# A change to a kernel

A Trainium2 kernel in raw Bass. Each change is traced through the code before it is run; then its result is given, and at the end why.

## The kernel

This version passes the check below.

~~~python
import concourse.bass as bass
import numpy as np
from concourse import mybir
from contextlib import ExitStack
P = 128
BATCH = 2048
TILES = BATCH // P
D = 128
TABLES = 26
SLOTS = TABLES + 1
PAD = 32
NG = SLOTS - 1
HALF = SLOTS // 2
PAIRS = SLOTS * (SLOTS - 1) // 2
N1, N2 = 512, 256
C1 = N1 // P
PARTS = 2
GATHERED = 16
HOT = TABLES - GATHERED
FOUR = 4
BLOCKS = P // PAD
TILE_COLUMNS = BLOCKS * GATHERED // FOUR
BOTTOM_SLOT = GATHERED
ROWS = 128
RING = 5
TURNED = 2
SHARING = 2
KEPT = 17
STAGES = 5
ONEHOTS = 6
BOTTOMS = 6
PIECE_MAX = 4
BITE = 2
GROUPS_PER_BANK = 16
CHUNKS = [min(P, PAIRS - P * c) for c in range(-(-PAIRS // P))]
TAKEN = [8, 9, 9, 10, 9, 10, 9]
GROUPS = len(TAKEN)
STARTS = [sum(TAKEN[:n]) for n in range(GROUPS + 1)]
GROUP_OF = [n for n in range(GROUPS) for _ in range(TAKEN[n])]
WIDE = PAD * max(TAKEN)
UNITS = BLOCKS * TILES
LAST = UNITS - 2 * BLOCKS
THIRD = 2
FIRST = [HOT * n for n in range(GROUPS + 1)]
ORDER = [list(range(HOT)) if n < 2 else list(range(HOT))[::-1] for n in range(GROUPS)]
LOOKUPS = [(n, u) for n in range(GROUPS) for u in ORDER[n]]
LEAD = 5
HEAD_TURNS = {2: 0, 4: 1, 5: 2, 7: 3, 8: 4}
TURN_FROM, TURN_TO = 12, UNITS - BLOCKS
BY_DMA = list(range(TURN_FROM, TURN_TO))
DIRECT = [n for n in range(UNITS) if n not in BY_DMA]
NTH = {n: k for order in (DIRECT, BY_DMA) for k, n in enumerate(order)}
JOBS = [(2 * m, 2 * m + 1) for m in range(TILES // 2 - 1)] + [(TILES - 2,), (TILES - 1,)]
JOB_OF = {t: (g, tiles.index(t)) for g, tiles in enumerate(JOBS) for t in tiles}
def fold_rows(k):
    ends = [0] + [-(-(HALF + P * (c + 1)) // NG) for c in range(len(CHUNKS) - 1)] + [HALF + 1]
    return ends[k], ends[k + 1]
def pieces(chunks, most):
    return list(range(0, chunks, most)) + [chunks]
def kept(begin, end):
    out = []
    while begin < end:
        stop = min(end, (begin // KEPT + 1) * KEPT)
        out.append((begin, stop, slice(begin % KEPT, begin % KEPT + stop - begin)))
        begin = stop
    return out
def pick(rows):
    order = sorted(range(TABLES), key=lambda f: (rows[f], f))
    return order[:HOT], sorted(order[HOT:])
def features(hot, gathered):
    return [1 + f for f in gathered] + [0] + [1 + f for f in hot]
def pair_row(a, b):
    f, g = min(a, b), max(a, b)
    return f * SLOTS - f * (f + 1) // 2 + g - f - 1
def folded_pairs():
    out = []
    for e in range(HALF, HALF + PAIRS):
        r, c = e // NG, e % NG
        if c >= HALF - r:
            out.append((HALF - r, c + 1))
        else:
            out.append((HALF + r, HALF + 1 + r + c))
    return out
def build(nc, table, rows_in, hot_ids, hot_tables, bottom_t, w1, b1, w2, row_vecs, out):
    fp32, fp32r, i16, i32 = mybir.dt.float32, mybir.dt.float32r, mybir.dt.int16, mybir.dt.int32
    ALU = mybir.AluOpType
    ACT = mybir.ActivationFunctionType
    HC = [t.shape[1] // D for t in hot_tables]
    HC_MAX = max(HC)
    PIECE = [pieces(c, PIECE_MAX) for c in HC]
    BITES = [pieces(c, BITE) for c in HC]
    FIRST_PIECE = [sum(len(p) - 1 for p in PIECE[:u]) for u in range(HOT + 1)]
    PIECE_OF = [(u, h) for u in range(HOT) for h in range(len(PIECE[u]) - 1)]
    ASKED = [(i, u, h) for i, (n, u) in enumerate(LOOKUPS) for h in range(len(BITES[u]) - 1)]
    FIRST_ASKED = [sum(1 for i, u, h in ASKED if LOOKUPS[i][0] < n) for n in range(GROUPS)]
    ASKED_AT = {(i, h): p for p, (i, u, h) in enumerate(ASKED)}
    PRODUCTS = [[PARTS * sum(HC[u] for u in order[:k]) for k in range(len(order) + 1)] for order in ORDER]
    with ExitStack() as ctx:
        def sb(name, shape, dt=fp32):
            return ctx.enter_context(nc.sbuf_tensor(name, shape, dt))
        def ps(name, shape, dt=fp32):
            return ctx.enter_context(nc.psum_tensor(name, shape, dt))
        def sem(name):
            return ctx.enter_context(nc.semaphore(name))
        ident = sb("ident", [P, P])
        rows_sb = sb("rows_sb", [P, (TILES + 1) * TILE_COLUMNS], i32)
        idx = rows_sb[:, TILE_COLUMNS:(TILES + 1) * TILE_COLUMNS]
        X = sb("X", [P, RING, BLOCKS, D])
        planes = sb("planes", [P, TURNED, BLOCKS, 2, D], i16)
        turned = sb("turned", [P, TURNED, 2 * BLOCKS, P], i16)
        XT = sb("XT", [P, KEPT, PAD, SLOTS])
        ids_wide = sb("ids_wide", [ROWS, HOT, WIDE], i16)
        row_number = sb("row_number", [P, HC_MAX], i16)
        row_value = sb("row_value", [P, HC_MAX])
        minus_number = sb("minus_number", [P, HC_MAX], i16)
        minus_value = sb("minus_value", [P, HC_MAX])
        stage_sb = sb("stage_sb", [ROWS, STAGES * PIECE_MAX * D])
        stage = [stage_sb[:, PIECE_MAX * D * s:PIECE_MAX * D * (s + 1)] for s in range(STAGES)]
        tab = [sb(f"tab{u}", [ROWS, PARTS, HC[u] * D], fp32r) for u in range(HOT)]
        onehot = [sb(f"onehot{s}", [ROWS, BITE, WIDE], fp32r) for s in range(ONEHOTS)]
        bottomT = sb("bottomT", [P, BOTTOMS, P])
        Z = sb("Z", [P, NG, PAD])
        folded = sb("folded", [P, HALF + 1, NG])
        fill_mask = sb("fill_mask", [P, HALF - 1, HALF - 1])
        w1_sb = sb("w1_sb", [P, len(CHUNKS) + 1, N1])
        w2_sb = sb("w2_sb", [P, C1, N2])
        b1_sb = sb("b1_sb", [P, C1])
        vec_sb = sb("vec_sb", [P, 2, N2])
        h1T = stage_sb[:, 0:C1 * 2 * P].rearrange("p (c s) -> p c s", c=C1)
        zt_at = [C1 * 2 * P + len(CHUNKS) * 2 * P * s for s in range(3)]
        ZT = [stage_sb[:, zt_at[s]:zt_at[s + 1]].rearrange("p (c t s) -> p c t s", t=2, s=P) for s in range(2)]
        h2 = sb("h2", [P, N2])
        y = sb("y", [P, TILES])
        distance = turned[:].rearrange("p s k r -> p (s k r)").bitcast(fp32)[:, 0:WIDE]
        xt_ps = ps("xt_ps", [P, 512])
        gram_ps = ps("gram_ps", [P, 2, 512])
        hot_ps = [ps(f"hot_ps{b}", [P, 512]) for b in range(2)]
        zt_ps = ps("zt_ps", [P, 512])
        h2_ps = ps("h2_ps", [P, 512])
        h1_ps = ps("h1_ps", [P, 512])
        rows_head_in = sem("rows_head_in")
        rows_loaded = sem("rows_loaded")
        idx_head_ready = sem("idx_head_ready")
        idx_ready = sem("idx_ready")
        gathered = [sem(f"gathered{g}") for g in range(RING)]
        ids_first_in = sem("ids_first_in")
        ids_low_in = sem("ids_low_in")
        ids_high_in = sem("ids_high_in")
        stage_in = [sem(f"stage_in{s}") for s in range(STAGES)]
        bottom_in = [sem(f"bottom_in{s}") for s in range(BOTTOMS // 2)]
        w1_in = sem("w1_in")
        w2_in = sem("w2_in")
        b1_in = sem("b1_in")
        vecs_in = sem("vecs_in")
        ident_zero = sem("ident_zero")
        ident_ready = sem("ident_ready")
        mask_ones = sem("mask_ones")
        mask_ready = sem("mask_ready")
        rows_counted = sem("rows_counted")
        row_values = sem("row_values")
        minus_counted = sem("minus_counted")
        minus_values = sem("minus_values")
        distance_ready = sem("distance_ready")
        onehot_shared = sem("onehot_shared")
        pads_zero = sem("pads_zero")
        zt_pads_zero = sem("zt_pads_zero")
        part0 = sem("part0")
        part1 = sem("part1")
        onehot_ready = sem("onehot_ready")
        piece_used = sem("piece_used")
        hot_full = sem("hot_full")
        hot_placed = sem("hot_placed")
        bottom_placed = sem("bottom_placed")
        planes_ready = sem("planes_ready")
        xt_full = sem("xt_full")
        turned_in = [sem(f"turned_in{s}") for s in range(TURNED)]
        xt_moved = sem("xt_moved")
        gram_full = sem("gram_full")
        z_ready = sem("z_ready")
        last_copied = sem("last_copied")
        last_folded = sem("last_folded")
        last_turned = sem("last_turned")
        last_moved = sem("last_moved")
        folded_high = sem("folded_high")
        folded_all = sem("folded_all")
        zt_full = sem("zt_full")
        zt_moved = sem("zt_moved")
        h1_full = sem("h1_full")
        h1_moved = sem("h1_moved")
        h2_full = sem("h2_full")
        h2_moved = sem("h2_moved")
        prod_done = sem("prod_done")
        y_out = sem("y_out")
        block = ctx.enter_context(nc.Block())
        def wait(eng, s, value):
            if value > 0:
                eng.wait_ge(s, value)
        def hot_bank(i):
            if i < FIRST[THIRD]:
                return hot_ps[i % 2]
            return (hot_ps[0], hot_ps[1], xt_ps)[(i - FIRST[THIRD]) % 3]
        def width(n):
            return PAD * TAKEN[n]
        def last_bank(c):
            return (zt_ps, gram_ps[:, 0, :], gram_ps[:, 1, :])[c]
        def h1_bank(g, c):
            if g < len(JOBS) - 1:
                return h1_ps[:, 2 * P * (c % 2):2 * P * (c % 2) + P * len(JOBS[g])]
            return (h1_ps, hot_ps[0], hot_ps[1], xt_ps)[c][:, 0:P]
        def slice_of(b):
            n = GROUP_OF[b] + 1
            if n == GROUPS:
                return n, 0, 0
            at = b - STARTS[n - 1]
            return n, PRODUCTS[n][-1] * at // TAKEN[n - 1], PRODUCTS[n][-1] * (at + 1) // TAKEN[n - 1]
        def ended(b):
            n, low, high = slice_of(b)
            return [FIRST[n] + k for k in range(HOT) if low < PRODUCTS[n % GROUPS][k + 1] <= high]
        def placed_in(b):
            early = STARTS[GROUP_OF[b] + 2] - KEPT if GROUP_OF[b] + 2 <= GROUPS else 0
            if b < early:
                return []
            if b == early:
                return [i for k in range(STARTS[GROUP_OF[b]], b + 1) for i in ended(k)]
            return ended(b)
        def pieces_ended(b):
            n, low, high = slice_of(b)
            return [ASKED_AT[FIRST[n] + k, h] for k, u in enumerate(ORDER[n % GROUPS]) for h in range(len(BITES[u]) - 1)
                    if low < PRODUCTS[n % GROUPS][k] + PARTS * BITES[u][h + 1] <= high]
        def is_shared(p):
            i, u, h = ASKED[p]
            return LOOKUPS[i][0] < SHARING and h == 1 and i > 0
        def shared_until(p):
            return sum(1 for k in range(p) if is_shared(k))
        def is_last(p):
            i, u, h = ASKED[p]
            return h == len(BITES[u]) - 2
        def asked_of(q):
            u, k = PIECE_OF[q]
            return [ASKED_AT[u, h] for h in range(len(BITES[u]) - 1) if PIECE[u][k] <= BITES[u][h] < PIECE[u][k + 1]]
        def wait_bottom(eng, t):
            eng.wait_ge(bottom_in[t // 2 % 3], 16 * (t // BOTTOMS + 1))
        @block.sync
        def _(sp):
            LOW = HOT // 2
            def turn(n):
                k = NTH[n]
                if k == 0:
                    sp.wait_ge(onehot_shared, shared_until(len(ASKED)))
                sp.wait_ge(planes_ready, k + 1)
                if k >= TURNED:
                    sp.wait_ge(xt_moved, BY_DMA[k - TURNED] + 1)
                sp.dma_start_transpose(turned[:, k % TURNED, :, :], planes[:, k % TURNED, :, :, :].rearrange("p k h d -> p (k h d)")
                                       ).then_inc(turned_in[k % TURNED], 16)
            def load_low_ids(n):
                sp.wait_ge(onehot_ready, ASKED_AT[FIRST[n - 1] + LOW, 0])
                if n <= SHARING:
                    sp.wait_ge(onehot_shared, shared_until(ASKED_AT[FIRST[n - 1] + LOW, 0]))
                sp.dma_start(ids_wide[:, 0:LOW, 0:width(n)],
                             hot_ids[n:n + 1, 0:LOW, 0:width(n)].to_broadcast([ROWS, LOW, width(n)])
                             ).then_inc(ids_low_in, 16)
            def load_high_ids(n):
                wait(sp, onehot_ready, ASKED_AT[FIRST[n], 0])
                if 0 < n <= SHARING:
                    sp.wait_ge(onehot_shared, shared_until(ASKED_AT[FIRST[n], 0]))
                sp.dma_start(ids_wide[:, LOW:HOT, 0:width(n)],
                             hot_ids[n:n + 1, LOW:HOT, 0:width(n)].to_broadcast([ROWS, HOT - LOW, width(n)])
                             ).then_inc(ids_high_in, 16)
            def load_piece(q):
                u, h = PIECE_OF[q]
                begin, end = PIECE[u][h], PIECE[u][h + 1]
                wait(sp, part1, q - STAGES + 1)
                sp.dma_start(stage[q % STAGES][:, 0:D * (end - begin)], hot_tables[u][:, D * begin:D * end]
                             ).then_inc(stage_in[q % STAGES], 16)
            def load_bottom(k):
                slot = k % (BOTTOMS // 2)
                if k >= BOTTOMS // 2:
                    sp.wait_ge(h1_full, C1 * (k - BOTTOMS // 2 + 1))
                    sp.wait_ge(bottom_placed, 2 * (k - BOTTOMS // 2 + 1))
                sp.dma_start(bottomT[:, 2 * slot:2 * slot + 2, :], bottom_t[:, 2 * k:2 * k + 2, :]
                             ).then_inc(bottom_in[slot], 16)
            sp.dma_start(rows_sb[:, 0:2 * TILE_COLUMNS], rows_in[:, 0:2 * TILE_COLUMNS]).then_inc(rows_head_in, 16)
            for q in range(STAGES):
                load_piece(q)
            sp.dma_start(rows_sb[:, 2 * TILE_COLUMNS:], rows_in[:, 2 * TILE_COLUMNS:]).then_inc(rows_loaded, 16)
            load_high_ids(0)
            for q in range(STAGES, FIRST_PIECE[HOT]):
                load_piece(q)
            sp.dma_start(b1_sb[:], b1).then_inc(b1_in, 16)
            load_bottom(0)
            load_low_ids(1)
            load_high_ids(1)
            load_bottom(1)
            load_bottom(2)
            sp.dma_start(w1_sb[:], w1).then_inc(w1_in, 16)
            sp.dma_start(w2_sb[:], w2).then_inc(w2_in, 16)
            sp.dma_start(vec_sb[:], row_vecs.to_broadcast([P, 2, N2])).then_inc(vecs_in, 16)
            for b in range(min(STARTS[1], TURN_FROM - LEAD), LAST):
                n = GROUP_OF[b]
                if b == STARTS[n] and n + 1 < GROUPS:
                    load_low_ids(n + 1)
                if b + LEAD in BY_DMA:
                    turn(b + LEAD)
                if b == STARTS[n] + 2 and n + 1 < GROUPS:
                    load_high_ids(n + 1)
                k = b // (2 * BLOCKS) + 1
                if b % (2 * BLOCKS) == 3 and BOTTOMS // 2 <= k < TILES // 2:
                    load_bottom(k)
            sp.wait_ge(prod_done, TILES)
            sp.dma_start(out, y[:]).then_inc(y_out, 16)
            sp.wait_ge(y_out, 16)
        @block.gpsimd
        def _(pool):
            pool.memset(ident[:], 0.0).then_inc(ident_zero, 1)
            pool.wait_ge(ident_zero, 1)
            pool.affine_select(out=ident[:], in_=ident[:], compare_op=ALU.not_equal, fill=1.0, base=0,
                               pattern=[[-1, P]], channel_multiplier=1).then_inc(ident_ready, 1)
            pool.iota(row_number[:], pattern=[[ROWS, HC_MAX]], base=0, channel_multiplier=1
                      ).then_inc(rows_counted, 1)
            pool.iota(minus_number[:], pattern=[[-ROWS, HC_MAX]], base=0, channel_multiplier=-1
                      ).then_inc(minus_counted, 1)
            pool.memset(fill_mask[:], 1.0).then_inc(mask_ones, 1)
            pool.wait_ge(mask_ones, 1)
            pool.affine_select(out=fill_mask[:], in_=fill_mask[:], compare_op=ALU.is_ge, fill=0.0,
                               base=HALF - 2, pattern=[[-1, HALF - 1], [-1, HALF - 1]], channel_multiplier=0
                               ).then_inc(mask_ready, 1)
            pool.wait_ge(idx_head_ready, 1)
            for n in range(UNITS):
                if n == BLOCKS:
                    pool.wait_ge(idx_ready, 1)
                before = n - RING
                if before >= 0 and before in BY_DMA:
                    pool.wait_ge(planes_ready, NTH[before] + 1)
                elif before >= 0:
                    pool.wait_ge(xt_full, NTH[before] + 1)
                for k in range(FOUR):
                    column = FOUR * n + k
                    pool.indirect_dma_start(X[:, n % RING, k, :], None, table,
                                            bass.IndirectOffsetOnAxis(idx[:, column:column + 1], 0)
                                            ).then_inc(gathered[n % RING], 16)
        @block.tensor
        def _(pe):
            def transposes(n):
                if n not in DIRECT:
                    return
                pe.wait_ge(gathered[n % RING], 16 * FOUR * (n // RING + 1))
                if NTH[n] > 0:
                    pe.wait_ge(xt_moved, DIRECT[NTH[n] - 1] + 1)
                for k in range(FOUR):
                    mm = pe.transpose(xt_ps[:, P * k:P * (k + 1)], X[:, n % RING, k, :], ident[:])
                mm.then_inc(xt_full, 1)
            def gram(b, count=1):
                t, j = b // BLOCKS, b % BLOCKS
                n = GROUP_OF[b + count - 1]
                if b == 0:
                    pe.wait_ge(pads_zero, 1)
                pe.wait_ge(xt_moved, b + count)
                if STARTS[n] in range(b, b + count):
                    pe.wait_ge(hot_placed, FIRST[n + 1])
                if j == 0:
                    pe.wait_ge(bottom_placed, t + 1)
                    wait(pe, z_ready, t)
                for pos in range(PAD * j, PAD * (j + count)):
                    group, q = pos // 4, pos % 4
                    at = NG * (group % GROUPS_PER_BANK)
                    sample = XT[:, (BLOCKS * t + pos // PAD) % KEPT, pos % PAD, :]
                    mm = pe.matmul(gram_ps[PAD * q:PAD * q + SLOTS, group // GROUPS_PER_BANK, at:at + NG],
                                   sample, sample[:, 1:SLOTS], start=True, stop=True)
                mm.then_inc(gram_full, count)
            def lookups(n, begin, end):
                for at in range(begin, end):
                    k = sum(1 for p in PRODUCTS[n][1:] if p <= at)
                    i, u = FIRST[n] + k, ORDER[n][k]
                    c, part = (at - PRODUCTS[n][k]) // PARTS, (at - PRODUCTS[n][k]) % PARTS
                    if at == PRODUCTS[n][k]:
                        wait(pe, hot_placed, i - (1 if i < FIRST[THIRD] + 2 else 2))
                    h = sum(1 for begin in BITES[u][1:] if begin <= c)
                    p = ASKED_AT[i, h]
                    if part == 0 and c == BITES[u][h]:
                        if n == 0 and c in PIECE[u]:
                            pe.wait_ge(part0, FIRST_PIECE[u] + PIECE[u].index(c) + 1)
                            pe.wait_ge(part1, FIRST_PIECE[u] + PIECE[u].index(c) + 1)
                        pe.wait_ge(onehot_ready, p + 1)
                        if is_shared(p):
                            pe.wait_ge(onehot_shared, shared_until(p + 1))
                    mm = pe.matmul(hot_bank(i)[:, 0:width(n)], tab[u][:, part, D * c:D * (c + 1)],
                                   onehot[p % ONEHOTS][:, c - BITES[u][h], 0:width(n)],
                                   start=(c == 0 and part == 0), stop=(c == HC[u] - 1 and part == PARTS - 1))
                    if at + 1 == PRODUCTS[n][k + 1]:
                        mm.then_inc(hot_full, 1)
                    elif part == PARTS - 1 and c + 1 == BITES[u][h + 1]:
                        mm.then_inc(piece_used, 1)
            def z_transposes(t):
                if t == 0:
                    pe.wait_ge(zt_pads_zero, 1)
                pe.wait_ge(folded_all, t + 1)
                wait(pe, zt_moved, t)
                pairs = folded[:].rearrange("p r c -> p (r c)")[:, HALF:HALF + PAIRS]
                for c, k in enumerate(CHUNKS):
                    mm = pe.transpose(zt_ps[0:k, P * c:P * (c + 1)], pairs[:, P * c:P * c + k], ident[:])
                mm.then_inc(zt_full, 1)
            def layer1(g, c):
                tiles = JOBS[g]
                count = len(tiles)
                if c == 0:
                    if g == 0:
                        pe.wait_ge(w1_in, 16)
                    pe.wait_ge(zt_moved, tiles[-1] + 1)
                    wait_bottom(pe, tiles[0])
                if c % 2 == 0:
                    wait(pe, h1_moved, C1 * g + c)
                bottom = tiles[0] % BOTTOMS
                pe.matmul(h1_bank(g, c), w1_sb[:, len(CHUNKS), P * c:P * (c + 1)],
                          bottomT[:, bottom:bottom + count, :], start=True, stop=False)
                for j, k in enumerate(CHUNKS):
                    mm = pe.matmul(h1_bank(g, c), w1_sb[0:k, j, P * c:P * (c + 1)],
                                   ZT[g % 2][0:k, j, 0:count, :], start=False, stop=(j == len(CHUNKS) - 1))
                mm.then_inc(h1_full, 1)
            def bottoms_last(begin, end):
                g = len(JOBS) - 1
                wait_bottom(pe, TILES - 1)
                pe.wait_ge(h1_moved, C1 * g)
                pe.wait_ge(hot_placed, len(LOOKUPS))
                if end == C1:
                    pe.wait_ge(xt_moved, UNITS)
                for c in range(begin, end):
                    pe.matmul(h1_bank(g, c), w1_sb[:, len(CHUNKS), P * c:P * (c + 1)],
                              bottomT[:, (TILES - 1) % BOTTOMS, :], start=True, stop=False)
            def z_transpose_last(c):
                k = CHUNKS[c]
                pe.wait_ge(last_folded, c + 1)
                if c == 0:
                    pe.wait_ge(zt_moved, TILES - 1)
                pairs = folded[:].rearrange("p r c -> p (r c)")[:, HALF:HALF + PAIRS]
                pe.transpose(last_bank(c)[0:k, 0:P], pairs[:, P * c:P * c + k], ident[:]).then_inc(last_turned, 1)
            def layer1_last(c, j):
                g = len(JOBS) - 1
                k = CHUNKS[j]
                if c == 0:
                    pe.wait_ge(last_moved, j + 1)
                mm = pe.matmul(h1_bank(g, c), w1_sb[0:k, j, P * c:P * (c + 1)], ZT[g % 2][0:k, j, 0, :],
                               start=False, stop=(j == len(CHUNKS) - 1))
                if j == len(CHUNKS) - 1:
                    mm.then_inc(h1_full, 1)
            def layer2(t, begin=0, end=C1):
                g = JOB_OF[t][0]
                if t == 0:
                    pe.wait_ge(w2_in, 16)
                if begin == 0:
                    wait(pe, h2_moved, t)
                for c in range(begin, end):
                    pe.wait_ge(h1_moved, C1 * g + c + 1)
                    mm = pe.matmul(h2_ps[:, 0:N2], h1T[:, c, P * (t % 2):P * (t % 2 + 1)], w2_sb[:, c, :],
                                   start=(c == 0), stop=(c == C1 - 1))
                if end == C1:
                    mm.then_inc(h2_full, 1)
            def mlp(t, j):
                g = t // 2 - 1
                if j == 1 and t > 0:
                    z_transposes(t - 1)
                if g >= 0:
                    if t % 2 == 0 and j >= 2:
                        layer1(g, j - 2)
                    if t % 2 == 1 and j < 2:
                        layer1(g, j + 2)
                    if t % 2 == 1 and j >= 2:
                        layer2(2 * g + j - 2)
            def half_tile(b):
                t, j = b // BLOCKS, b % BLOCKS
                lookups(*slice_of(b))
                if b + LEAD < TURN_FROM:
                    transposes(b + LEAD)
                lookups(*slice_of(b + 1))
                gram(b, 2)
                mlp(t, j)
                mlp(t, j + 1)
                if b + 1 + LEAD < TURN_FROM:
                    transposes(b + 1 + LEAD)
            def last_blocks():
                b, t = LAST, TILES - 2
                pe.wait_ge(hot_placed, 1 + max(i for i in range(len(LOOKUPS)) if hot_bank(i) is xt_ps))
                gram(b, 2)
                z_transposes(t - 1)
                transposes(b + 4)
                layer1(len(JOBS) - 3, 0)
                layer1(len(JOBS) - 3, 1)
                gram(b + 2, 2)
                transposes(b + 5)
                layer1(len(JOBS) - 3, 2)
                layer1(len(JOBS) - 3, 3)
                layer2(t - 2)
                layer2(t - 1)
                b, t = LAST + BLOCKS, TILES - 1
                gram(b)
                z_transposes(t - 1)
                transposes(b + 2)
                layer1(len(JOBS) - 2, 0)
                layer1(len(JOBS) - 2, 1)
                gram(b + 1)
                layer1(len(JOBS) - 2, 2)
                layer1(len(JOBS) - 2, 3)
                transposes(b + 3)
                gram(b + 2)
                bottoms_last(0, C1 - 1)
                gram(b + 3)
                layer2(t - 1, 0, C1 - 1)
                z_transpose_last(0)
                layer2(t - 1, C1 - 1, C1)
                z_transpose_last(1)
                bottoms_last(C1 - 1, C1)
                for c in range(C1):
                    layer1_last(c, 0)
                z_transpose_last(2)
                for c in range(C1):
                    for j in range(1, len(CHUNKS)):
                        layer1_last(c, j)
                layer2(t)
            pe.wait_ge(ident_ready, 1)
            for u in range(HOT):
                lookups(0, PRODUCTS[0][u], PRODUCTS[0][u + 1])
                if u in HEAD_TURNS:
                    transposes(HEAD_TURNS[u])
            for b in range(0, LAST, 2):
                half_tile(b)
            last_blocks()
        def move_direct(eng, copy, b):
            eng.wait_ge(xt_full, NTH[b] + 1)
            wait(eng, gram_full, b - KEPT + 1)
            copy(XT[:, b % KEPT, :, 0:GATHERED].rearrange("d s (k f) -> d s k f", f=FOUR),
                 xt_ps[:].rearrange("d (k s f) -> d s k f", s=PAD, f=FOUR)).then_inc(xt_moved, 1)
        def move_turned(eng, copy, b):
            slot = NTH[b] % TURNED
            words = XT[:].bitcast(i16).rearrange("d b s (f h) -> d b s f h", h=2)
            eng.wait_ge(turned_in[slot], 16 * (NTH[b] // TURNED + 1))
            wait(eng, gram_full, b - KEPT + 1)
            for h in range(2):
                moved = copy(words[:, b % KEPT, :, 0:GATHERED, h].rearrange("d s (k f) -> d s k f", f=FOUR),
                             turned[:, slot, h::2, :].rearrange("d k (s f) -> d s k f", f=FOUR))
            moved.then_inc(xt_moved, 1)
        @block.vector
        def _(dve):
            def one_hot(p):
                if p >= len(ASKED):
                    return
                i, u, h = ASKED[p]
                n = LOOKUPS[i][0]
                if p == 0:
                    dve.wait_ge(ids_first_in, 16)
                k = i - FIRST[n]
                if h == 0 and k == (1 if n == 0 else 0):
                    dve.wait_ge(ids_low_in, 16 * (n + 1))
                if k == HOT // 2 and h == 0:
                    dve.wait_ge(ids_high_in, 16 * (n + 1))
                before = p - ONEHOTS
                if before >= 0 and is_last(before):
                    dve.wait_ge(hot_full, ASKED[before][0] + 1)
                elif before >= 0:
                    dve.wait_ge(piece_used, sum(1 for k in range(before + 1) if not is_last(k)))
                for c in range(BITES[u][h], BITES[u][h + 1] - (1 if is_shared(p) else 0)):
                    compared = dve.tensor_scalar(onehot[p % ONEHOTS][:, c - BITES[u][h], 0:width(n)],
                                                 ids_wide[:, k, 0:width(n)], row_value[:, c:c + 1], None, ALU.is_equal)
                compared.then_inc(onehot_ready, 1)
            def z_transpose(t):
                dve.wait_ge(gram_full, BLOCKS * (t + 1))
                wait(dve, folded_all, t)
                dve.transpose(Z[:].rearrange("p g (b m) -> p g b m", b=2),
                              gram_ps[:, :, 0:NG * GROUPS_PER_BANK].rearrange("p b (m g) -> p g b m", g=NG)
                              ).then_inc(z_ready, 1)
            def fold(t):
                dve.wait_ge(z_ready, t + 1)
                wait(dve, zt_full, t)
                dve.tensor_copy(folded[:], Z[:, :, HALF::-1].rearrange("p g f -> p f g")).then_inc(folded_high, 1)
                dve.wait_ge(folded_high, t + 1)
                first = PAD * (HALF - 1) + HALF + 1 + PAD + 1
                low = Z[:].rearrange("p g f -> p (g f)")[:, first:first + (PAD + 1) * (HALF - 1)]
                dve.copy_predicated(folded[:, 1:HALF, 0:HALF - 1], fill_mask[:].bitcast(i32),
                                    low.rearrange("p (r c) -> p r c", c=PAD + 1)[:, :, 0:HALF - 1]
                                    ).then_inc(folded_all, 1)
            def fold_last(k):
                begin, end = fold_rows(k)
                if k == 0:
                    dve.wait_ge(z_ready, TILES)
                    dve.wait_ge(zt_full, TILES - 1)
                dve.tensor_copy(folded[:, begin:end, :],
                                Z[:, :, HALF::-1].rearrange("p g f -> p f g")[:, begin:end, :]).then_inc(last_copied, 1)
                dve.wait_ge(last_copied, k + 1)
                first = PAD * (HALF - 1) + HALF + 1 + PAD + 1
                low = Z[:].rearrange("p g f -> p (g f)")[:, first:first + (PAD + 1) * (HALF - 1)]
                low = low.rearrange("p (r c) -> p r c", c=PAD + 1)
                r, e = max(begin, 1), min(end, HALF)
                dve.copy_predicated(folded[:, r:e, 0:HALF - 1], fill_mask[:, r - 1:e - 1, :].bitcast(i32),
                                    low[:, r - 1:e - 1, 0:HALF - 1]).then_inc(last_folded, 1)
            def move_zt(t):
                g, at = JOB_OF[t]
                dve.wait_ge(zt_full, t + 1)
                if t == 0:
                    dve.wait_ge(part1, FIRST_PIECE[HOT])
                wait(dve, h1_full, C1 * (g - 1))
                dve.tensor_copy(ZT[g % 2][:, :, at, :],
                                zt_ps[:, 0:len(CHUNKS) * P].rearrange("p (c s) -> p c s", s=P)).then_inc(zt_moved, 1)
            def layer3(t):
                if t == 0:
                    dve.wait_ge(vecs_in, 16)
                dve.wait_ge(h2_full, t + 1)
                wait(dve, prod_done, t)
                dve.tensor_tensor(h2[:], h2_ps[:, 0:N2], vec_sb[:, 0, :], ALU.add).then_inc(h2_moved, 1)
                dve.wait_ge(h2_moved, t + 1)
                dve.scalar_tensor_tensor(h2[:], h2[:], 0.0, vec_sb[:, 1, :], ALU.max, ALU.mult,
                                         accum_out=y[:, t:t + 1]).then_inc(prod_done, 1)
            def split_second(q):
                u, h = PIECE_OF[q]
                at = slice(D * PIECE[u][h], D * PIECE[u][h + 1])
                dve.wait_ge(part0, q + 1)
                dve.tensor_tensor(tab[u][:, 1, at], stage[q % STAGES][:, 0:at.stop - at.start], tab[u][:, 0, at],
                                  ALU.subtract).then_inc(part1, 1)
            def step(b):
                t, j = b // BLOCKS, b % BLOCKS
                if j == 0 and t > 0:
                    z_transpose(t - 1)
                if j == 2 and 0 < t < TILES - 2:
                    move_zt(t - 1)
                freed = pieces_ended(b)
                for p in freed[:1]:
                    one_hot(p + ONEHOTS)
                if 3 <= t < TILES - 2 and t % 2 == 1 and j == 3:
                    layer3(t - 3)
                for p in freed[1:]:
                    one_hot(p + ONEHOTS)
                if j == 0 and t > 0:
                    fold(t - 1)
                if t >= 4 and t % 2 == 0 and j == 0:
                    if t == TILES - 2:
                        move_zt(t - 1)
                    layer3(t - 3)
                if t == TILES - 2 and j == 2:
                    layer3(t - 2)
                if t == TILES - 1 and j == 0:
                    move_zt(t - 1)
                    layer3(t - 2)
            chunks = idx.rearrange("p (t c) -> p t c", t=TILES)
            starts = rows_sb[:, 0:TILE_COLUMNS].rearrange("p (t c) -> p t c", t=1)
            dve.wait_ge(rows_head_in, 16)
            dve.tensor_tensor(chunks[:, 0:1, :], chunks[:, 0:1, :], starts, ALU.add).then_inc(idx_head_ready, 1)
            dve.wait_ge(rows_counted, 1)
            dve.tensor_copy(row_value[:], row_number[:]).then_inc(row_values, 1)
            dve.wait_ge(minus_counted, 1)
            dve.tensor_copy(minus_value[:], minus_number[:]).then_inc(minus_values, 1)
            dve.wait_ge(row_values, 1)
            for q in range(FIRST_PIECE[HOT]):
                if q == FIRST_PIECE[1]:
                    dve.wait_ge(rows_loaded, 16)
                    dve.tensor_tensor(chunks[:, 1:, :], chunks[:, 1:, :],
                                      starts.to_broadcast([P, TILES - 1, TILE_COLUMNS]), ALU.add).then_inc(idx_ready, 1)
                for p in asked_of(q):
                    one_hot(p)
                split_second(q)
            dve.memset(gram_ps[:], 0.0).then_inc(pads_zero, 1)
            dve.wait_ge(mask_ready, 1)
            for p in range(FIRST_ASKED[1], FIRST_ASKED[1] + ONEHOTS):
                one_hot(p)
            for b in range(TILES * BLOCKS):
                step(b)
            z_transpose(TILES - 1)
            for k in range(len(CHUNKS)):
                fold_last(k)
            layer3(TILES - 2)
            layer3(TILES - 1)
        @block.scalar
        def _(act):
            def move(n):
                if n in DIRECT:
                    move_direct(act, nc.scalar.copy, n)
                else:
                    move_turned(act, nc.scalar.copy, n)
            def split_words(n):
                if n not in BY_DMA:
                    return
                k = NTH[n]
                act.wait_ge(gathered[n % RING], 16 * FOUR * (n // RING + 1))
                if k >= TURNED:
                    act.wait_ge(turned_in[k % TURNED], 16 * (k // TURNED))
                act.copy(planes[:, k % TURNED, :, :, :],
                         X[:, n % RING, :, :].bitcast(i16).rearrange("p k (d h) -> p k h d", h=2)
                         ).then_inc(planes_ready, 1)
            def place_hot(i):
                n, u = LOOKUPS[i]
                act.wait_ge(hot_full, i + 1)
                wait(act, gram_full, STARTS[n + 1] - KEPT)
                for begin, end, at in kept(STARTS[n], STARTS[n + 1]):
                    columns = slice(PAD * (begin - STARTS[n]), PAD * (end - STARTS[n]))
                    placed = act.copy(XT[:, at, :, BOTTOM_SLOT + 1 + u],
                                      hot_bank(i)[:, columns].rearrange("d (b s) -> d b s", s=PAD))
                placed.then_inc(hot_placed, 1)
            def place_bottom(t):
                if t == TILES:
                    return
                wait(act, gram_full, BLOCKS * (t + 1) - KEPT)
                wait_bottom(act, t)
                bottoms = bottomT[:, t % BOTTOMS, :].rearrange("d (q g) -> d g q", q=4)
                for begin, end, at in kept(BLOCKS * t, BLOCKS * (t + 1)):
                    rows = slice(PAD // 4 * (begin - BLOCKS * t), PAD // 4 * (end - BLOCKS * t))
                    placed = act.copy(XT[:, at, :, BOTTOM_SLOT].rearrange("d b (g q) -> d (b g) q", q=4), bottoms[:, rows, :])
                placed.then_inc(bottom_placed, 1)
            def relu(g, c):
                tiles = JOBS[g]
                act.wait_ge(h1_full, C1 * g + (c + 1 if g == len(JOBS) - 1 else c - c % 2 + 2))
                if c == 0:
                    wait(act, h2_full, tiles[0] if len(tiles) == 2 else tiles[0] - 1)
                if g == 0 and c == 0:
                    act.wait_ge(part1, FIRST_PIECE[HOT])
                at = P * (tiles[0] % 2)
                act.activation(h1T[:, c, at:at + P * len(tiles)], h1_bank(g, c), ACT.Relu,
                               bias=b1_sb[:, c:c + 1]).then_inc(h1_moved, 1)
            def split_first(q):
                u, h = PIECE_OF[q]
                at = slice(D * PIECE[u][h], D * PIECE[u][h + 1])
                act.wait_ge(stage_in[q % STAGES], 16 * (q // STAGES + 1))
                act.copy(tab[u][:, 0, at], stage[q % STAGES][:, 0:at.stop - at.start]).then_inc(part0, 1)
            def relus(t, j):
                g = t // 2 - 1
                if t < TILES - 2 and g >= 0 and t % 2 == 1 and j % 2 == 0:
                    relu(g, j)
                    relu(g, j + 1)
            def step(b):
                t, j = b // BLOCKS, b % BLOCKS
                relus(t, j)
                placed = placed_in(b)
                for i in placed[:1]:
                    place_hot(i)
                split_words(b + LEAD)
                for p in pieces_ended(b):
                    one_hot_share(p + ONEHOTS)
                for i in placed[1:]:
                    place_hot(i)
                if j == 2:
                    place_bottom(t + 1)
                if b + LEAD < TURN_FROM:
                    move(b + LEAD)
                if b + LEAD - 1 in BY_DMA:
                    move(b + LEAD - 1)
            def last_blocks():
                b = LAST
                place_bottom(TILES - 1)
                move(b + 4)
                relu(len(JOBS) - 3, 0)
                relu(len(JOBS) - 3, 1)
                move(b + 5)
                relu(len(JOBS) - 3, 2)
                relu(len(JOBS) - 3, 3)
                move(b + 6)
                for c in range(C1):
                    relu(len(JOBS) - 2, c)
                move(b + 7)
                for k in range(len(CHUNKS)):
                    act.wait_ge(last_turned, k + 1)
                    act.copy(ZT[(len(JOBS) - 1) % 2][0:CHUNKS[k], k, 0, :], last_bank(k)[0:CHUNKS[k], 0:P]
                             ).then_inc(last_moved, 1)
                for c in range(C1):
                    relu(len(JOBS) - 1, c)
            LOW = HOT // 2
            act.dma_start(ids_wide[:, 0:1, 0:width(0)], hot_ids[0:1, 0:1, 0:width(0)].to_broadcast([ROWS, 1, width(0)])
                          ).then_inc(ids_first_in, 16)
            act.dma_start(ids_wide[:, 1:LOW, 0:width(0)],
                          hot_ids[0:1, 1:LOW, 0:width(0)].to_broadcast([ROWS, LOW - 1, width(0)])
                          ).then_inc(ids_low_in, 16)
            act.memzero(zt_ps[:]).then_inc(zt_pads_zero, 1)
            def one_hot_share(p):
                if p >= len(ASKED) or not is_shared(p):
                    return
                i, u, h = ASKED[p]
                n, c = LOOKUPS[i][0], BITES[u][h + 1] - 1
                if n == 0 and u == 1:
                    act.wait_ge(minus_values, 1)
                if u == (1 if n == 0 else 0):
                    act.wait_ge(ids_low_in, 16 * (n + 1))
                if u == HOT // 2:
                    act.wait_ge(ids_high_in, 16 * (n + 1))
                before = p - ONEHOTS
                if before >= 0 and is_last(before):
                    act.wait_ge(hot_full, ASKED[before][0] + 1)
                elif before >= 0:
                    act.wait_ge(piece_used, sum(1 for k in range(before + 1) if not is_last(k)))
                wait(act, onehot_shared, shared_until(p))
                act.activation(distance[:, 0:width(n)], ids_wide[:, u, 0:width(n)], ACT.Abs, bias=minus_value[:, c:c + 1]
                               ).then_inc(distance_ready, 1)
                act.wait_ge(distance_ready, shared_until(p) + 1)
                act.activation(onehot[p % ONEHOTS][:, c - BITES[u][h], 0:width(n)], distance[:, 0:width(n)], ACT.Relu,
                               bias=1.0, scale=-1.0).then_inc(onehot_shared, 1)
            for u in range(HOT):
                for q in range(FIRST_PIECE[u], FIRST_PIECE[u + 1]):
                    split_first(q)
                    for p in asked_of(q):
                        one_hot_share(p)
                if u > 0:
                    place_hot(u - 1)
                if u - 1 in HEAD_TURNS:
                    move(HEAD_TURNS[u - 1])
            for p in range(FIRST_ASKED[1], FIRST_ASKED[1] + ONEHOTS - 1):
                one_hot_share(p)
            place_hot(HOT - 1)
            if HOT - 1 in HEAD_TURNS:
                move(HEAD_TURNS[HOT - 1])
            one_hot_share(FIRST_ASKED[1] + ONEHOTS - 1)
            act.wait_ge(b1_in, 16)
            place_bottom(0)
            for b in range(LAST):
                step(b)
            last_blocks()
def kernel(**inputs):
    import numpy as _np
    import concourse.bacc as _bacc
    from concourse import mybir as _mybir
    from concourse.bass_utils import run_bass_kernel_spmd as _run
    tables = [_np.asarray(inputs[f"tbl_{f}"]) for f in range(TABLES)]
    hot, rest = pick([t.shape[0] for t in tables])
    ids = _np.asarray(inputs["ids"])
    pos = _np.arange(P)
    lane = PAD * (pos % 4) + pos // 4
    sample = lane[None, :] * TILES + _np.arange(TILES)[:, None]
    starts = _np.cumsum([0] + [tables[f].shape[0] for f in rest])[:-1].astype(_np.int32)
    wanted = ids[sample][:, :, rest].reshape(TILES, BLOCKS, PAD, GATHERED // FOUR, FOUR)
    columns = wanted.transpose(2, 4, 0, 1, 3).reshape(P, TILES * TILE_COLUMNS)
    starts = _np.tile(starts.reshape(GATHERED // FOUR, FOUR).T, (PAD, BLOCKS))
    hot_ids = _np.zeros((GROUPS, HOT, WIDE), _np.int16)
    blocks = ids[sample][:, :, hot].reshape(TILES * BLOCKS, PAD, HOT)
    for n in range(GROUPS):
        hot_ids[n, :, :PAD * TAKEN[n]] = blocks[STARTS[n]:STARTS[n + 1]].reshape(-1, HOT).T[ORDER[n]]
    feature = features(hot, rest)
    pairs = [pair_row(feature[a], feature[b]) for a, b in folded_pairs()]
    order = pairs + [0] * (P * len(CHUNKS) - PAIRS) + [PAIRS + d for d in range(D)]
    w1 = _np.asarray(inputs["W_top1"])[order].reshape(len(CHUNKS) + 1, P, N1).transpose(1, 0, 2)
    host = {
        "table": _np.concatenate([tables[f] for f in rest], axis=0),
        "rows": _np.concatenate([starts, columns], axis=1),
        "hot_ids": hot_ids,
        "bottom_t": _np.asarray(inputs["r_bottom_output"]).reshape(P, TILES, D).transpose(2, 1, 0),
        "w1": w1,
        "b1": _np.asarray(inputs["b_top1"]).reshape(C1, P).T,
        "w2": _np.asarray(inputs["W_top2"]).reshape(C1, P, N2).transpose(1, 0, 2),
        "vecs": _np.stack([_np.asarray(inputs["b_top2"]), _np.asarray(inputs["W_top3"])[:, 0]])[None],
    }
    for u, f in enumerate(hot):
        padded = _np.pad(tables[f], ((0, -tables[f].shape[0] % ROWS), (0, 0)))
        host[f"hot{u}"] = padded.reshape(-1, ROWS, D).transpose(1, 0, 2).reshape(ROWS, -1)
    nc = _bacc.Bacc("TRN2", target_bir_lowering=False, num_devices=1, dynamic_dma_scratch_size=2048)
    arrays, dram = {}, {}
    for name, a in host.items():
        a = _np.ascontiguousarray(a)
        arrays[f"in_{name}_dram"] = a
        dram[name] = nc.dram_tensor(f"in_{name}_dram", a.shape, _mybir.dt.from_np(a.dtype), kind="ExternalInput").ap()
    out = nc.dram_tensor("out_0_dram", (P, TILES), _mybir.dt.float32, kind="ExternalOutput").ap()
    build(nc, dram["table"], dram["rows"], dram["hot_ids"], [dram[f"hot{u}"] for u in range(HOT)],
          dram["bottom_t"], dram["w1"], dram["b1"], dram["w2"], dram["vecs"], out)
    r = _run(nc, [arrays], core_ids=[0])
    return _np.asarray(r.results[0]["out_0_dram"]).reshape(BATCH, 1)
~~~

## The check

Each version is built for the chip and then run in the instruction-level simulator with its race detector on. The run must end, and the outputs must be finite and agree with the reference within bounds. A version can fail by a data race, a semaphore race, a deadlock, NaN or inf, wrong values, a read of memory that it has not written, or a refusal by the build. The simulator fills memory that was never written with NaN and refuses most reads of bytes that still belong to an earlier tile.

## Change 1, to the kernel above

~~~diff
--- before.py
+++ after.py
@@ -22,7 +22,7 @@
 TILE_COLUMNS = BLOCKS * GATHERED // FOUR
 BOTTOM_SLOT = GATHERED
 ROWS = 128
-RING = 5
+RING = 6
 TURNED = 2
 SHARING = 2
 KEPT = 17
@@ -33,7 +33,7 @@
 BITE = 2
 GROUPS_PER_BANK = 16
 CHUNKS = [min(P, PAIRS - P * c) for c in range(-(-PAIRS // P))]
-TAKEN = [8, 9, 9, 10, 9, 10, 9]
+TAKEN = [4, 8, 9, 9, 9, 9, 8, 8]
 GROUPS = len(TAKEN)
 STARTS = [sum(TAKEN[:n]) for n in range(GROUPS + 1)]
 GROUP_OF = [n for n in range(GROUPS) for _ in range(TAKEN[n])]
@@ -45,7 +45,7 @@
 ORDER = [list(range(HOT)) if n < 2 else list(range(HOT))[::-1] for n in range(GROUPS)]
 LOOKUPS = [(n, u) for n in range(GROUPS) for u in ORDER[n]]
 LEAD = 5
-HEAD_TURNS = {2: 0, 4: 1, 5: 2, 7: 3, 8: 4}
+HEAD_TURNS = {3: 0, 5: 1, 6: 2, 8: 3, 9: 4}
 TURN_FROM, TURN_TO = 12, UNITS - BLOCKS
 BY_DMA = list(range(TURN_FROM, TURN_TO))
 DIRECT = [n for n in range(UNITS) if n not in BY_DMA]
@@ -726,12 +726,16 @@
                 relus(t, j)
                 placed = placed_in(b)
                 for i in placed[:1]:
-                    place_hot(i)
+                    if i not in ended(b):
+                        place_hot(i)
                 split_words(b + LEAD)
+                for i in placed[1:]:
+                    if i not in ended(b):
+                        place_hot(i)
                 for p in pieces_ended(b):
+                    if is_last(p) and ASKED[p][0] in placed:
+                        place_hot(ASKED[p][0])
                     one_hot_share(p + ONEHOTS)
-                for i in placed[1:]:
-                    place_hot(i)
                 if j == 2:
                     place_bottom(t + 1)
                 if b + LEAD < TURN_FROM:
~~~

### Trace

1. Diff, hunk by hunk.
 - `RING` goes from 5 to 6: it touches `X`, the `gathered` semaphores and the pool's reuse waits.
 - `TAKEN` becomes `[4, 8, 9, 9, 9, 9, 8, 8]`: it touches `GROUPS`, `STARTS`, `WIDE`, `FIRST`, `ORDER`, the shapes of `ids_wide`, `onehot` and `hot_ids`, and which blocks run and place each group's lookups.
 - `HEAD_TURNS` moves direct transposes 0..4 to after lookups 3, 5, 6, 8, 9 (`xt_ps`, `xt_full`, `xt_moved`).
 - The scalar `step` interleaves `place_hot` with `one_hot_share`: the order of `hot_placed` and `onehot_shared` increments.

2. Sizes. The sum 4+8+9+9+9+9+8+8 is 64 = `UNITS`. `STARTS` = 0, 4, 12, 21, 30, 39, 48, 56, 64. `WIDE` falls from 320 to 288. Per partition `X` grows by 2048 B, `ids_wide` shrinks by 10·32·2 = 640 B, and `onehot` shrinks by 6·2·32·4 = 1536 B. The net is −128 B, so space is no concern. A lookup output is 288 fp32 columns, inside one 512-column bank. `distance` is a 288-column window of 1024 fp32, so it fits.

3. Ring of six. Does anything reuse an `X` slot early? For n = 6 the pool waits `xt_full` ≥ 1, for n = 18 it waits `planes_ready` ≥ 1 (block 12), and for n = 63 it waits on block 57, `planes_ready` ≥ 46. The readers wait `16 * FOUR * (n // RING + 1)` on their own slot's semaphore. An increment for n+6 is issued only after the consumer of n has passed that wait. No semaphore race there.

4. Head. PE does lookups 8, transposes(3), lookups 9, transposes(4). `transposes(4)` needs `xt_moved` ≥ 4, which is `move(3)`, issued by the scalar engine at u = 9 after `place_hot(8)`. Lookup 9 needs `hot_placed` ≥ 8, given by `place_hot(7)` at u = 8. The shares for group 1 need only `piece_used` or `hot_full` ≤ 10. `move(4)` follows `place_hot(9)` through the existing `if HOT - 1 in HEAD_TURNS`. No cycle appears.

5. Scalar `step`, b = 0..3. Group 1's products are now spread over four blocks, so several ascending-size lookups can end in one block. Could a share be stuck behind a placement? The loop walks `pieces_ended(b)` in order, placing lookup i when its last piece appears and then issuing the share for p + 6, whose condition is that p was used. PE needs `hot_placed` ≥ i − 1 and shares of pieces already released. The order matches PE's, and every ended lookup is placed exactly once, because its last piece lies in the same slice as its end. That closes the deadlock question for this hunk.

6. Delayed placement. `early` for groups 1..6 of b is 4, 13, 22, 31, 39, 47. At b = 12 nothing is placed; at b = 13 the scalar engine places `ended(12)` first, waiting `gram_full` ≥ 13. That comes from `gram(12, 2)`, which follows slices 12 and 13, 2/9 of the products. With descending table size in group 3, at most the third lookup has begun, and three banks exist. At b = 48 `early` is 47, so plain `ended(b)` is used, and `gram_full` ≥ 47 is met by `gram(46, 2)`. The last group, at b ≥ 56, yields empty slices. All 80 placements are done by step 55, before `gram(56, 2)` waits for 80.

7. Sharing of `xt_ps`. `hot_bank(i)` returns `xt_ps` when i ≥ `FIRST[THIRD]` = 20 and (i − 20) % 3 == 2, first at i = 22. Group 2's lookups run in the blocks of group 1. Those blocks were 8..16 and are now 4..11. The direct transposes use the same bank: `if b + LEAD < TURN_FROM: transposes(b + LEAD)` runs n = 9, 10, 11 at b = 4, 5, 6. So the two uses are now close together or overlapping. What orders them?

8. Before writing `xt_ps`, lookup 22 runs `wait(pe, hot_placed, i - 2)`, i.e. `hot_placed` ≥ 20, meaning `place_hot(19)`. In the earlier version lookup 19 ended at block 7, so this placement was in scalar step 7, after `move(11)` in step 6; the count thereby covered the last read of `xt_ps`. Now lookup 19 ends in block 3 and is placed in scalar step 3, while `move(8)` is at the end of step 3 and `move(9)`, `move(10)`, `move(11)` come in steps 4, 5, 6. The count of 20 covers none of these four reads.

9. Does another wait close it? `gram(6, 2)` waits `xt_moved` ≥ 8, `gram(8, 2)` waits ≥ 10, and only `gram(10, 2)` waits ≥ 12. In `half_tile(10)` both `lookups(*slice_of(10))` and `lookups(*slice_of(11))` precede `gram(10, 2)`, and they are group 2's last slices. So every possible start of lookup 22 lies before the first gram wait that covers `move(11)`. `bottom_placed` ≥ 3 in `gram(8, 2)` comes from `place_bottom(2)` in step 6, which precedes `move(11)` there. Lookup 22's `onehot_ready` comes from the vector engine, whose waits in its steps up to there are `piece_used`, `hot_full`, `ids_*_in` and gram counts. `is_shared` is false for group 2, so no scalar share is involved. `transposes(11)` waits only for `move(10)`.

10. Two cases remain, depending on table sizes not printed. If lookup 22 starts after `transposes(11)`, its matmuls write `xt_ps` with nothing ordering them after the scalar read in `move(11)`. If it starts earlier, in slices 4..6, it also writes over transposed data awaiting `move(9)` or `move(10)`, and a following transpose can overwrite its partial sums. Either way a TensorE write and a ScalarE read of one bank are unordered; the Trainium skill's PSUM page says that a bank shared by two engines at once is a collision rather than a stall, and must be guarded by a semaphore per bank and quadrant.

11. Other users of moved schedules. SP starts at b = min(4, 7) = 4, loads low ids(2) at 4 and high ids(2) at 6, each behind `onehot_ready` and `onehot_shared` counts. `turn(12)` at b = 7 waits for all shares before `turned` replaces `distance`. No cycle is visible.

12. Weighing. Space, ring, head order and placement order hold. The write of `xt_ps` by lookup 22 against `move(11)` is unordered for any table sizes, since its only covering count moved from scalar step 7 to step 3. Wrong values may follow from it, but the unordered access should be reported first. The forecast is a data race on the `xt_ps` bank.

Verdict before the run: it fails with a data race (chance of passing: 4 in 100).

### Result

The version failed with a data race.

~~~text
PsumBankConflict: PSUM bank conflict (core 0): PE WRITE(xt_ps) and the earlier Activation READ(xt_ps) both use PSUM bank 0, partitions 0-31, and nothing orders them: the earlier instruction is Activation instruction #100 and engine PE is only synchronized with Activation instructions through #97.
Prior Instruction I-7330 : ACT TensorCopy wait:S[xt_full]>=10 out=[dt.float32@XT_set+7776:[[14688, 128], [27, 32], [1, 16]]] in=[dt.float32@xt_ps_set:[[512, 128], [4, 32], [128, 4], [1, 4]]]  update:S[xt_moved]++1
Current Instruction I-1926 :  PE Matmult wait:S[onehot_ready]>=101 out=[dt.float32@xt_ps_set:[[512, 128], [1, 288]]] in=[dt.float32r@onehot4_set:[[576, 128], [1, 288]], dt.float32r@tab7_set:[[2560, 128], [1, 128]]] start_tensor_calc=True stop_tensor_calc=False tile_size=(128, 128) tile_position=(0, 0) 
~~~

## Trying a fix

Steps 8 and 10 found it. The write into `tab7`'s product, waiting `onehot_ready` ≥ 101, is lookup 22; the read waiting `xt_full` ≥ 10 is `move(9)`. It starts before `transposes(10)`, so `THIRD` must keep lookups off `xt_ps` until group 3; a wait there for `move(11)` would deadlock.

~~~diff
--- before.py
+++ after.py
@@ -41,5 +41,5 @@
 UNITS = BLOCKS * TILES
 LAST = UNITS - 2 * BLOCKS
-THIRD = 2
+THIRD = 3
 FIRST = [HOT * n for n in range(GROUPS + 1)]
 ORDER = [list(range(HOT)) if n < 2 else list(range(HOT))[::-1] for n in range(GROUPS)]
~~~

The first lookup on `xt_ps` becomes 32, in slice 12 or later. It waits for `hot_placed` ≥ 30, and `place_hot(29)` follows `move(11)`. Lookups 30 and 31 still wait for placements 28 and 29, so the bank switch is covered. Group 2 has only two banks, but none of its placements is delayed. The remaining risk is a second fault, hidden so far, in the moved groups or the scalar order. Chance of passing: 85 in 100.

The patched version passed the check.

The run confirms that the patched version is clean in the simulator; it was not run on a chip. The patch cures the fault: lookups and direct transposes no longer share `xt_ps` in blocks 4..11. It gives up the third bank for lookups 20 to 29, so lookups 22 to 31 each wait for the placement two before them instead of three. Changing only the first test in `hot_bank` would not be enough: the wait in `lookups` uses the same `THIRD`, and lookup 22 on `hot_ps[0]` would wait for placement 19 where it needs placement 20. The remaining hunks were not tested singly.

## Why change 1 failed

The deciding rule is in the Trainium skill's PSUM page: two engines on one bank and quadrant need a semaphore, because the hardware does not arbitrate. In the passing kernel `place_hot(19)` came in scalar step 7, after `move(11)` in step 6, so the count of 20 protected the bank.

On a chip the harm would be a collision or lost data: `transposes(10)` can also overwrite the partial sums of lookup 22 (not run).

The trace in hindsight. The forecast of a data race on `xt_ps` was right. Steps 7 and 8 decided it, and they hold.

Step 4 is false in "need only": a share also waits for `distance_ready` and for the earlier shares in `onehot_shared`, and one of table 0 waits for `ids_low_in`. Step 9 is false in "waits only for `move(10)`": `transposes(11)` also waits for `gathered`. Neither slip changes the forecast.

Step 10 is false in "in slices 4..6": the two largest of ten lookups come first in group 2 and take at least 1/5 of the products, more than the 1/8 of one slice, so a start in slice 4 is impossible.

Step 12 is false in "against `move(11)` is unordered for any table sizes". With a start in slice 5, the two lookups before it take less than 1/4 of the products, so lookup 22, which is no larger than either, takes less than 1/8 and ends by slice 6. All its writes then precede `transposes(11)`, which `move(11)` waits for. The unordered reader in the message is `move(9)`. The matmuls of lookup 22 that fall in slice 6 are not ordered after `move(10)` either.

Table sizes were not printed; the message fixes the case as slice 5. The pass of the patched version supports what the trace says of the ring, the head and the placement order, in the simulator.

To carry over. When a schedule change moves work between blocks, check every PSUM bank or other buffer whose use changes at a fixed index. Recount whether some wait before its first new use still covers the last access of the old use.
